# A change to a kernel

A Trainium2 kernel in raw Bass. Each change is traced through the code before it is run; then its result is given, and at the end why.

## The inputs

From the reference program:

~~~python
kernel_name = 'mk_adaln_d1_jaxref_r4_297c4b'
~~~

The reference program's inputs, by name, type and shape:

~~~text
L0_attn_hidden_states: float32 [2, 2048, 256]
L0_attn_ln_gamma: float32 [256]
L0_attn_ln_beta: float32 [256]
L0_attn_W_qkv: float32 [768, 256]
L0_attn_b_qkv: float32 [768]
L0_attn_W_out: float32 [256, 256]
L0_attn_b_out: float32 [256]
L0_ffn_gate_w: float32 [8, 256]
L0_ffn_gate_b: float32 [8]
L0_ffn_w1: float32 [8, 256, 256]
L0_ffn_b1: float32 [8, 256]
L0_ffn_w2: float32 [8, 256, 256]
L0_ffn_b2: float32 [8, 256]
L0_ffn_w3: float32 [8, 256, 256]
L0_ffn_b3: float32 [8, 256]
L0_c: float32 [2, 256]
L0_wmod: float32 [256, 1536]
~~~

## The kernel

This version passes the check below. Parts that the changes do not touch are left out, as marked.

~~~python
import concourse.bass as bass
from concourse import mybir
from contextlib import ExitStack
P = 128
B, S, H = 2, 2048, 256
HEADS, HD = 16, 16
EXPERTS = 8
EPS = 1e-5
FLOOR = 0.25
KC = H // P
CHUNK = 512
CHUNKS = S // CHUNK
TILES = CHUNK // P
STILES = S // P
HEADROWS = B * HEADS
PARTS = 3
TERMS = 6
TROWS = TERMS * HD
# ... lines 19 to 33 stand in the diff
    def sb(name, shape, dt=f32):
        return ctx.enter_context(nc.sbuf_tensor(name, shape, dt))
    def sem(name):
        return ctx.enter_context(nc.semaphore(name))
    with ctx:
        q_parts = nc.dram_tensor("q_parts", [PARTS, HEADROWS * HD, S], bf16, kind="Internal").ap()
        k_parts = nc.dram_tensor("k_parts", [PARTS, HEADROWS * HD, S], bf16, kind="Internal").ap()
        xs = sb("xs", [P, B, STILES, H])
        cs = sb("cs", [P, NCOLS])
        rs = sb("rs", [P, NROWS])
# ... lines 44 to 50 stand in the diff
        idf = sb("idf", [P, P])
# ... lines 52 to 89 stand in the diff
            return small[:, at[0] - n:at[0]]
        stats = [piece(TILES * 6).rearrange("p (t n) -> p t n", n=6) for _ in range(B)]
        mv = [piece(TILES * 2).rearrange("p (t n) -> p t n", n=2) for _ in range(B)]
# ... lines 93 to 106 stand in the diff
        gcw = [piece(32).rearrange("p (t e) -> p t e", e=EXPERTS) for _ in range(B)]
        g1 = [piece(4) for _ in range(B)]
        rec = [piece(4) for _ in range(B)]
        gidx = [sb(f"gidx{b}", [P, TILES, 8], u32) for b in range(B)]
# ... lines 111 to 125 stand in the diff
        wmod_in = sem("wmod_in")
        sig_done = sem("sig_done")
# ... lines 128 to 130 left out
        fixed_done = sem("fixed_done")
        dve_step = sem("dve_step")
# ... lines 133 to 149 left out
        scores_mm = sem("scores_mm")
        max_done = sem("max_done")
        top_done = sem("top_done")
        m_parts = sem("m_parts")
        mt_mm = sem("mt_mm")
        mt_copied = sem("mt_copied")
        m_in = [sem(f"m_in{s}") for s in range(2)]
        st_mm = sem("st_mm")
        exp_done = sem("exp_done")
        pv_mm = sem("pv_mm")
        acc_out = sem("acc_out")
        ctx_mm = sem("ctx_mm")
        ctx_done = sem("ctx_done")
        c_copied = sem("c_copied")
        ct_mm = sem("ct_mm")
# ... lines 165 to 169 left out
        ht_ready = sem("ht_ready")
# ... lines 171 to 173 left out
        cw_ready = sem("cw_ready")
        cwt_mm = sem("cwt_mm")
# ... lines 176 to 194 stand in the diff
            eng.nop(nofuse=True)
        def on_two(ap, n):
            return ap.unsqueeze(1).to_broadcast([P, n, ap.shape[1]])
        block = ctx.enter_context(nc.Block())
        @block.sync
        def _(sp):
            sp.dma_start(cs[:, :], cols).then_inc(cols_in, 16)
            sp.dma_start(wm, wmod.rearrange("(k p) n -> p k n", p=P)).then_inc(wmod_in, 16)
            xv = x.rearrange("b (t p) f -> p b t f", p=P)
            for c in range(CHUNKS):
                for b in range(B):
                    t = ds(c * TILES, TILES)
                    sp.dma_start(xs[:, b, t, :], xv[:, b, t, :]).then_inc(x_in, 16)
            sp.dma_start(rs[:, :], rows).then_inc(const_in, 16)
# ... lines 209 to 235 left out
            def steps(i, first, last):
                for s in range(2):
                    if not (last and s == 1):
                        if not (first and s == 0):
                            sp.wait_ge(st_mm, (i * 2 + s) * (CHUNKS * STILES))
# ... lines 241 to 245 left out
                        load_m(n + 1, (c + 1) % 2, (s + (c + 1) // CHUNKS) % 2, (c + 1) % CHUNKS)
            steps(0, True, False)
# ... lines 248 to 267 stand in the diff
        def _(pe):
            mm = nc.tensor.matmul
# ... lines 270 to 285 left out
            with pe.Fori(0, CHUNKS) as c:
# ... lines 287 to 295 left out
                for b in range(B):
# ... lines 297 to 304 left out
                    for u in range(2):
                        if b:
                            pe.wait_ge(v_ready, c * (2 * B) + (u + 1))
                        for t in (2 * u, 2 * u + 1):
                            for k in range(KC):
                                last = mm(ps[:, 6 + u, (t % 2) * H:(t % 2 + 1) * H],
                                          xn_t[:, b, k, t * P:(t + 1) * P], wqkv[:, k, 2 * H:3 * H],
                                          start=(k == 0), stop=(k == KC - 1))
# ... lines 313 to 325 stand in the diff
                                    idb[:, :]).then_inc(mt_mm, 1)
            def pv(n, s, q):
                pe.wait_ge(exp_done, n * STILES + 4 * (q + 1))
                if q == 0 and not (isinstance(n, int) and n == 0):
                    pe.wait_ge(acc_out, n)
                for j in range(4):
                    k = 4 * q + j
                    last = mm(ps[32 * j:32 * (j + 1), ACC, :], vs[:, s, k, :], prob[:, k, :],
# ... lines 334 to 342 stand in the diff
                    for c in range(CHUNKS):
                        n = i * (2 * CHUNKS) + (s * CHUNKS + c)
                        step0 = first and s == 0 and c == 0
# ... lines 346 to 350 left out
                            pe.wait_ge(head_in[s2], (i + (s + 1) // 2 + 1) * (HEAD_DMAS * 16))
                        pe.wait_ge(m_in[c % 2], (i * CHUNKS + (s * CHUNKS + c) // 2 + 1) * (PARTS * 16))
# ... lines 353 to 361 stand in the diff
                                    scores(n + 2, s2, c2, k)
                            if q == 0:
                                if not step0:
# ... lines 365 to 367 left out
                            if q == 1 and not (last and s == 1 and c == CHUNKS - 1):
                                if not (first and s == 0 and c < 2):
                                    pe.wait_ge(ctx_done, n - 1)
                                m_transpose(n + 1, (c + 1) % 2)
                            if q == QUADS - 1 and not step0:
                                if not (last and s == 1 and c == CHUNKS - 1):
                                    pe.wait_ge(mt_copied, n + 2)
# ... lines 375 to 381 stand in the diff
            for n in range(2):
                for u in range(STILES):
                    scores(n, 0, n, u)
            m_transpose(0, 0)
            pe.wait_ge(mt_copied, 1)
# ... lines 387 to 391 left out
            pe.wait_ge(ctx_done, STEPS - 1)
            ctx_out(STEPS - 1, 1)
            with pe.Fori(0, CHUNKS) as c:
# ... lines 395 to 432 left out
                for b in range(B):
                    pe.wait_ge(cw_ready, c * B + (b + 1))
                    if b:
                        pe.wait_ge(cwt_ready, c * B + b)
# ... lines 437 to 439 left out
                    pe.wait_ge(cwt_ready, c * B + (b + 1))
                    if b:
# ... lines 442 to 478 stand in the diff
            act.wait_ge(cols_in, 16)
            nc.scalar.activation(sig, cs[:, C_COND:C_COND + 4], ACT.Exp, scale=-1.0).then_inc(sig_done, 1)
            act.wait_ge(const_in, CONSTS)
            with act.Fori(0, CHUNKS) as c:
# ... lines 483 to 485 left out
                for b in range(B):
                    act.wait_ge(xt_mm, c * B + (b + 1))
                    for k in range(KC):
                        nc.scalar.activation(xn_t[:, b, k, :], ps[:, k, :], ACT.Identity,
                                             scale=cs[:, C_LNG + k:C_LNG + k + 1],
                                             bias=cs[:, C_LNB + k:C_LNB + k + 1]).then_inc(xn_ready, 1)
                for b in range(B):
                    for o in range(4):
# ... lines 494 to 496 left out
                        bias = cs[:, C_BQK + o:C_BQK + o + 1]
                        nc.scalar.activation(qk_f[:, o, :], ps[:, 2 + o, :], ACT.Identity, bias=bias)
                        nc.scalar.activation(parts[:, b, o, 0, :], ps[:, 2 + o, :], ACT.Identity,
# ... lines 500 to 506 stand in the diff
                        n = i * (2 * CHUNKS) + (s * CHUNKS + c)
                        step0 = first and s == 0 and c == 0
                        for k in range(STILES):
# ... lines 510 to 523 stand in the diff
            steps(HEADROWS // 2 - 1, False, True)
            act.wait_ge(ctx_mm, STEPS - 2)
            acc_copy(STEPS - 1, 1)
            act.wait_ge(ctx_done, STEPS)
            with act.Fori(0, CHUNKS) as c:
                for b in range(B):
                    nc.scalar.activation(c_tile[b].rearrange("p t (h d) -> p h t d", d=HD),
                                         ctx_h[:, b, :, ds(c * TILES, TILES), :], ACT.Copy).then_inc(c_copied, 1)
                for b in range(B):
                    act.wait_ge(ct_mm, c * B + (b + 1))
                    for k in range(KC):
                        nc.scalar.activation(ctx_t[b][:, k, :], ps[:, k, :], ACT.Copy).then_inc(ct_ready, 1)
                for b in range(B):
                    act.wait_ge(var_ready, c * B + (2 * B * CHUNKS + b + 1))
                    nc.scalar.activation(std[b], var[b], ACT.Sqrt).then_inc(std_ready, 1)
                for b in range(B):
# ... lines 540 to 568 stand in the diff
            count = [0]
            def step(ins):
                ins.then_inc(dve_step, 1)
                count[0] += 1
                dve.wait_ge(dve_step, count[0])
            v.memset(vs[:, :, :, :], 0.0).then_inc(dve_step, 1)
            v.memset(k6[96:128, :, :], 1.0)
# ... lines 576 to 583 stand in the diff
            for k in range(KC):
                v.tensor_copy(cond_b[:, k], silu[:, k * B:(k + 1) * B].unsqueeze(2).to_broadcast([P, B, P])
# ... lines 586 to 604 left out
            LN = 7
# ... lines 606 to 628 left out
            base = count[0]
            per = B * (2 * LN + 4 * 2)
            with dve.Fori(0, CHUNKS) as c:
# ... lines 632 to 646 left out
                for b in range(B):
                    for o in range(4):
                        at = at0 + (2 * B * LN + (4 * b + o) * 2)
# ... lines 650 to 655 left out
                        v.tensor_tensor(parts[:, b, o, 2, :], rest[:, o % 2, :], parts[:, b, o, 1, :],
                                        ALU.subtract).then_inc(parts_ready, 1)
# ... lines 658 to 668 left out
            base += per * CHUNKS
            def maximum(n, par, o):
# ... lines 671 to 678 stand in the diff
                    dve.wait_ge(m_parts, n - 1)
                v.tensor_reduce(mtop[par], mx[par], AX.X, ALU.max).then_inc(top_done, 1)
            def context(n, at, par):
                dve.wait_ge(ctx_mm, n + 1)
                v.reciprocal(rec[par], ctx_ps[:, :, HD]).then_inc(dve_step, 1)
                dve.wait_ge(dve_step, at + 1)
                v.tensor_tensor(ctx_q[:, ds(n * TILES, TILES), :], ctx_ps[:, :, 0:HD],
                                rec[par].unsqueeze(2).to_broadcast([P, TILES, HD]),
                                ALU.mult).then_inc(ctx_done, 1)
            def steps(i, first, last):
                for s in range(2):
                    for c in range(CHUNKS):
                        n = i * (2 * CHUNKS) + (s * CHUNKS + c)
# ... lines 692 to 715 stand in the diff
            steps(HEADROWS // 2 - 1, False, True)
# ... lines 717 to 723 stand in the diff
                def link(ins, apart=False):
                    ins.then_inc(dve_step, 1)
                    k0[0] += 1
                    if apart:
                        wait_apart(dve, dve_step, at0 + k0[0])
                    else:
                        dve.wait_ge(dve_step, at0 + k0[0])
                for b in range(B):
# ... lines 732 to 738 left out
                    xt = xs[:, b, ds(c * TILES, TILES), :]
# ... lines 740 to 742 left out
                    k0[0] += LN
                    for t in range(TILES):
# ... lines 745 to 750 stand in the diff
                                         on_two(rs[:, R_GB:R_GB + EXPERTS], TILES), ALU.add))
                    link(v.tensor_reduce(g1[b], gl[b], AX.X, ALU.max))
                    v.tensor_tensor(gl[b], gl[b], g1[b].unsqueeze(2).to_broadcast([P, TILES, EXPERTS]),
                                    ALU.subtract).then_inc(gl_ready, 1)
                for b in range(B):
# ... lines 756 to 769 left out
                    link(v.tensor_tensor(gcw[b], gcw[b], gp[b][:, :, 0:1].to_broadcast(wide), ALU.mult))
                    link(v.tensor_tensor(gtop[b], iota, gidf[b][:, :, 1:2].to_broadcast(wide), ALU.is_equal))
                    link(v.tensor_tensor(gtop[b], gtop[b], gp[b][:, :, 1:2].to_broadcast(wide), ALU.mult))
# ... lines 773 to 815 stand in the diff
            pool.wait_ge(mod_done, 1)
            with pool.Fori(0, CHUNKS) as c:
                per = 3 * B
                for b in range(B):
                    h = h_tile[:, b]
                    pool.wait_ge(ln1_done, c * B + (b + 1))
                    g.tensor_tensor(h, h, on_two(mod[:, b, M_CA], TILES), ALU.mult).then_inc(pool_step, 1)
                    pool.wait_ge(pool_step, c * per + (b + 1))
                    g.tensor_tensor(h, h, on_two(mod[:, b, M_SA], TILES), ALU.add).then_inc(h_ready, 1)
                for b in range(B):
                    pool.wait_ge(h_ready, c * B + (b + 1))
                    at = c * per + (B + 2 * b)
                    r = xr_tile[:, b]
                    xt = xs[:, b, ds(c * TILES, TILES), :]
                    g.tensor_tensor(r, h_tile[:, b], on_two(mod[:, b, M_GA], TILES), ALU.mult).then_inc(pool_step, 1)
                    pool.wait_ge(pool_step, at + 1)
                    g.tensor_tensor(r, r, on_two(gabo[:, b], TILES), ALU.add).then_inc(pool_step, 1)
                    pool.wait_ge(pool_step, at + 2)
                    g.tensor_tensor(xt, xt, r, ALU.add).then_inc(xr_done, 1)
            base = 3 * B * CHUNKS
# ... lines 836 to 841 stand in the diff
                if not fresh:
                    pool.wait_ge(mt_mm, n - 1)
                wait_apart(pool, top_done, n + 1)
                pa = mparts[par]
                g.tensor_scalar(mneg, mtop[par], -1.0, None, ALU.mult).then_inc(pool_step, 1)
                wait_apart(pool, pool_step, at + 1)
                g.tensor_copy(pa[:, 0, :], mneg).then_inc(pool_step, 1)
                pool.wait_ge(pool_step, at + 2)
                g.tensor_tensor(mres, mneg, pa[:, 0, :], ALU.subtract).then_inc(pool_step, 1)
                wait_apart(pool, pool_step, at + 3)
                g.tensor_copy(pa[:, 1, :], mres).then_inc(pool_step, 1)
                pool.wait_ge(pool_step, at + 4)
                g.tensor_tensor(mres2, mres, pa[:, 1, :], ALU.subtract).then_inc(pool_step, 1)
                wait_apart(pool, pool_step, at + 5)
                g.tensor_copy(pa[:, 2, :], mres2).then_inc(m_parts, 1)
            def steps(i, first, last):
                for s in range(2):
                    for c in range(CHUNKS):
                        n = i * (2 * CHUNKS) + (s * CHUNKS + c)
                        if c == 1 and not (last and s == 1):
                            if not (first and s == 0):
                                wait_apart(pool, pv_mm, (i * 2 + s) * (CHUNKS * QUADS))
# ... lines 864 to 877 stand in the diff
    from concourse import bacc
    from concourse.bass_utils import run_bass_kernel_spmd
    a = {n.replace("L0_", ""): np.asarray(v) for n, v in inputs.items()}
    def columns(v):
        return v.reshape(-1, KC, P).transpose(2, 0, 1).reshape(P, -1)
# ... lines 883 to 891 stand in the diff
    eye = np.eye(P, dtype=np.float32)
# ... lines 893 to 905 left out
~~~

## The check

Each version is built for the chip and then run in the instruction-level simulator with its race detector on. The run must end, and the outputs must be finite and agree with the reference within bounds. A version can fail by a data race, a semaphore race, a deadlock, NaN or inf, wrong values, a read of memory that it has not written, or a refusal by the build. The simulator fills memory that was never written with NaN and refuses most reads of bytes that still belong to an earlier tile.

## Change 1, to the kernel above

~~~diff
--- before.py
+++ after.py
@@ -19,15 +19,15 @@
 HEAD_DMAS = 2 * TERMS
 VW = 32
 C_COND, C_BQK, C_LNG, C_LNB = 0, 4, 8, 10
-C_B1, C_B2 = 12, 28
+C_EB = 12
 C_IOTA, C_SEL = 44, 52
-NCOLS = 52 + HD + 1
+NCOLS = 52 + HD + 2
 R_BV, R_BO, R_GB = 0, H, 2 * H
 NROWS = 2 * H + EXPERTS
 SA, CA, GA, SB_, CB, GB = range(6)
 M_CA, M_SA, M_GA, M_GB = range(4)
 def build(nc, x, cols, rows, wmod, wqkv_t, wout_t, gate_t, w1, w2, w3, b3, ident, ident_b, out):
-    f32, bf16, u32 = mybir.dt.float32, mybir.dt.bfloat16, mybir.dt.uint32
+    f32, f32r, bf16, u32 = mybir.dt.float32, mybir.dt.float32r, mybir.dt.bfloat16, mybir.dt.uint32
     ALU, ACT, AX = mybir.AluOpType, mybir.ActivationFunctionType, mybir.AxisListType
     ds = bass.ds
     ctx = ExitStack()
@@ -44,7 +44,6 @@
         mod = sb("mod", [P, B, 4, H])
         gabo = sb("gabo", [P, B, H])
         modc = sb("modc", [P, 2, KC, B])
-        wqkv = sb("wqkv", [P, KC, 3 * H])
         wout = sb("wout", [P, KC, H])
         gatew = sb("gatew", [P, KC, EXPERTS])
         b3s = sb("b3s", [EXPERTS, H])
@@ -52,38 +51,9 @@
         idb = sb("idb", [P, P], bf16)
         cw = sb("cw", [P, B, STILES, EXPERTS])
         small = sb("small", [P, 512])
-        vall = sb("vall", [P, HEADROWS * STILES * HD])
-        call = sb("call", [P, HEADROWS * STILES * HD])
-        pall = sb("pall", [P, STILES * CHUNK])
-        wreg = sb("wreg", [P, KC * 6 * H])
-        q6 = sb("q6", [P, 2, S], bf16)
-        k6 = sb("k6", [P, 2, S], bf16)
-        vs = sb("vs", [P, 2, STILES, VW])
-        acc_sb = sb("acc_sb", [P, 2, CHUNK])
+        raw = sb("raw", [P, 3, KC, H])
+        exb = sb("exb", [P, 2, 2 * KC])
         t3 = sb("t3", [P, 4 * TILES * H])
-        v_heads = vall[:, :].rearrange("p (g t d) -> p g t d", t=STILES, d=HD)
-        h_t = vall[:, :].rearrange("p (k b s) -> p k b s", k=KC, b=B)
-        ctx_q = call[:, :].rearrange("p (n d) -> p n d", d=HD)
-        ctx_h = call[:, :].rearrange("p (b h t d) -> p b h t d", b=B, h=HEADS, d=HD)
-        s1 = call[:, :].rearrange("p (u b n) -> p u b n", u=4, b=B)
-        h_tile = s1[:, 0].rearrange("p b (t f) -> p b t f", f=H)
-        y_tile = s1[:, 1].rearrange("p b (t f) -> p b t f", f=H)
-        xn_t = s1[:, 2].rearrange("p b (k s) -> p b k s", k=KC)
-        xr_tile = s1[:, 3].rearrange("p b (t f) -> p b t f", f=H)
-        qk_f = pall[:, 0:4 * CHUNK].rearrange("p (o s) -> p o s", o=4)
-        parts = pall[:, 4 * CHUNK:].bitcast(bf16).rearrange("p (b o r s) -> p b o r s", b=B, o=4, r=PARTS)
-        rest = acc_sb
-        prob = pall[:, :].rearrange("p (k s) -> p k s", s=CHUNK)
-        acc = pall[:, :].rearrange("p (b t f) -> p b t f", b=B, f=H)
-        wm = wreg[:, :].rearrange("p (k n) -> p k n", k=KC)
-        wx = wreg[:, :].rearrange("p (s l k n) -> p s l k n", s=2, l=3, k=KC)
-        hid = call[:, 0:8 * CHUNK].rearrange("p (l b k s) -> p l b k s", l=2, b=B, k=KC)
-        o_tile = call[:, 8 * CHUNK:12 * CHUNK].rearrange("p (b t f) -> p b t f", b=B, f=H)
-        t3v = t3[:, :].rearrange("p (u n) -> p u n", u=4)
-        c_tile = [t3v[:, b].rearrange("p (t f) -> p t f", f=H) for b in range(B)]
-        z_tile = [t3v[:, 2 + b].rearrange("p (t f) -> p t f", f=H) for b in range(B)]
-        ctx_t = [acc_sb[:, :, :], vs[:, :, :, :].rearrange("p a t w -> p a (t w)")]
-        hc_t = [r[:, 0, :].bitcast(f32).rearrange("p (k s) -> p k s", k=KC) for r in (q6, k6)]
         at = [0]
         def piece(n):
             at[0] += n
@@ -93,14 +63,14 @@
         rstd = [piece(TILES) for _ in range(B)]
         var = [piece(TILES) for _ in range(B)]
         std = [piece(TILES) for _ in range(B)]
-        mx = [piece(8).rearrange("p (t n) -> p t n", n=2) for _ in range(2)]
+        mx = [piece(16).rearrange("p (t n) -> p t n", n=4) for _ in range(2)]
         silu = piece(4)
         mtop = [piece(4) for _ in range(2)]
         mneg = piece(4)
         mres = piece(4)
         mres2 = piece(4)
         sig = piece(4)
-        free_at_first = piece(2)
+        free_at_first = piece(3)
         gl = [piece(32).rearrange("p (t e) -> p t e", e=EXPERTS) for _ in range(B)]
         gp = [piece(32).rearrange("p (t e) -> p t e", e=EXPERTS) for _ in range(B)]
         gtop = [piece(32).rearrange("p (t e) -> p t e", e=8) for _ in range(B)]
@@ -111,15 +81,62 @@
         gidf = [sb(f"gidf{b}", [P, TILES, 8]) for b in range(B)]
         mparts = [sb(f"mparts{n}", [P, PARTS, TILES], bf16) for n in range(2)]
         mrows = [sb(f"mrows{n}", [PARTS * TILES, P], bf16) for n in range(2)]
+        cwt = sb("cwt", [EXPERTS, CHUNK])
+        sel_r = sb("sel_r", [P, HD + 2], f32r)
+        early = ExitStack()
+        def sb_early(name, shape, dt=f32):
+            return early.enter_context(nc.sbuf_tensor(name, shape, dt))
+        vall = sb_early("vall", [P, HEADROWS * STILES * HD])
+        pall = sb_early("pall", [P, STILES * CHUNK])
+        q6 = sb_early("q6", [P, 2, S], bf16)
+        k6 = sb_early("k6", [P, 2, S], bf16)
+        vs = sb_early("vs", [P, 2, STILES, VW])
+        acc_sb = sb_early("acc_sb", [P, 2, CHUNK])
+        acc_h = sb_early("acc_h", [P, 2, CHUNK], f32r)
+        acc_l = sb_early("acc_l", [P, 2, CHUNK], f32r)
+        early.close()
+        late = ExitStack()
+        def sb_late(name, shape, dt=f32):
+            return late.enter_context(nc.sbuf_tensor(name, shape, dt))
+        ht_h = sb_late("ht_h", [P, KC, B, S], f32r)
+        ht_l = sb_late("ht_l", [P, KC, B, S], f32r)
+        wx_h = sb_late("wx_h", [P, 2, 4, KC, H], f32r)
+        wx_l = sb_late("wx_l", [P, 2, 4, KC, H], f32r)
+        with nc.sbuf_tensor("call", [P, HEADROWS * STILES * HD], f32) as call:
+            pass
+        hid_h = sb_late("hid_h", [P, 2, B, KC, CHUNK], f32r)
+        hid_l = sb_late("hid_l", [P, 2, B, KC, CHUNK], f32r)
+        late.close()
+        v_heads = vall[:, :].rearrange("p (g t d) -> p g t d", t=STILES, d=HD)
+        ctx_q = call[:, :].rearrange("p (n d) -> p n d", d=HD)
+        ctx_h = call[:, :].rearrange("p (b h t d) -> p b h t d", b=B, h=HEADS, d=HD)
+        s1 = call[:, :].rearrange("p (u b n) -> p u b n", u=4, b=B)
+        h_tile = s1[:, 0].rearrange("p b (t f) -> p b t f", f=H)
+        y_tile = s1[:, 1].rearrange("p b (t f) -> p b t f", f=H)
+        xn_t = s1[:, 2].rearrange("p b (k s) -> p b k s", k=KC)
+        xr_tile = s1[:, 3].rearrange("p b (t f) -> p b t f", f=H)
+        wm = call[:, 0:KC * 6 * H].rearrange("p (k n) -> p k n", k=KC)
+        qk_f = pall[:, 0:4 * CHUNK].rearrange("p (o s) -> p o s", o=4)
+        parts = pall[:, 4 * CHUNK:].bitcast(bf16).rearrange("p (b o r s) -> p b o r s", b=B, o=4, r=PARTS)
+        rest = acc_sb
+        prob = pall[:, :].rearrange("p (k s) -> p k s", s=CHUNK)
+        t3v = t3[:, :].rearrange("p (u n) -> p u n", u=4)
+        wqkv = t3[:, 2 * TILES * H:2 * TILES * H + KC * 3 * H].rearrange("p (k n) -> p k n", k=KC)
+        z_tile = c_tile = [t3v[:, b].rearrange("p (t f) -> p t f", f=H) for b in range(B)]
+        hc_t = ctx_t = [t3v[:, 2 + b].rearrange("p (k s) -> p k s", k=KC) for b in range(B)]
+        h_full = t3v[:, 0].rearrange("p (n s) -> p n s", n=2)
         cond_b = t3v[:, 0, 0:KC * B * P].rearrange("p (k b n) -> p k b n", k=KC, b=B)
         gtmp = t3v[:, 1, 0:2 * H].rearrange("p (a n) -> p a n", a=2)
-        cwt = [wqkv[0:EXPERTS, b, 0:CHUNK] for b in range(B)]
+        w3g = t3v[:, 1, 0:KC * H].rearrange("p (k f) -> p k f", k=KC)
         ps = ctx.enter_context(nc.psum_tensor("ps", [P, 8, CHUNK], f32))
-        MISC, ACC, ST = 7, 6, 4
+        MISC, ACC = 7, 6
+        RING = [u % 3 for u in range(15)] + [1]
+        BACK = [4, 2, 4] + [3] * 12 + [2]
+        SCORE, ST = 0, 3
         acc_ps = ps[:, ACC, :]
-        ctx_ps = ps[:, MISC, 0:TILES * (HD + 1)].rearrange("p (t n) -> p t n", t=TILES)
+        ctx_ps = ps[:, MISC, 0:TILES * (HD + 2)].rearrange("p (t n) -> p t n", t=TILES)
         mt_ps = ps[0:PARTS * TILES, MISC, 0:P // 2].bitcast(bf16)
-        sel = cs[:, C_SEL:C_SEL + HD + 1]
+        sel = cs[:, C_SEL:C_SEL + HD + 2]
         cols_in = sem("cols_in")
         const_in = sem("const_in")
         x_in = sem("x_in")
@@ -176,19 +193,21 @@
         cwt_ready = sem("cwt_ready")
         b3_mm = sem("b3_mm")
         acc_init = sem("acc_init")
-        w_in = [sem(f"w_in{s}") for s in range(2)]
-        l1_mm = sem("l1_mm")
-        l1_out = sem("l1_out")
-        l2_mm = sem("l2_mm")
-        l2_out = sem("l2_out")
+        acc_low = sem("acc_low")
+        ht_low = sem("ht_low")
+        raw_in = sem("raw_in")
+        w_step = sem("w_step")
+        w_split = sem("w_split")
+        h_mm = sem("h_mm")
+        relu_out = sem("relu_out")
+        low_out = sem("low_out")
         l3_mm = sem("l3_mm")
         l3_out = sem("l3_out")
-        o_ready = sem("o_ready")
         o_out = [sem(f"o_out{b}") for b in range(B)]
         CONSTS = 7 * 16
         STEPS = HEADROWS * CHUNKS
         QUADS = STILES // 4
-        OPS = 2 * TILES
+        OPS = 4 * TILES
         FLAT = EXPERTS * CHUNKS
         def wait_apart(eng, semaphore, value):
             eng.wait_ge(semaphore, value)
@@ -248,20 +267,19 @@
             with sp.Fori(1, HEADROWS // 2 - 1) as i:
                 steps(i, False, False)
             steps(HEADROWS // 2 - 1, False, True)
-            def load_weights(e, s):
+            def load_weights(e):
                 for l, w in enumerate((w1, w2, w3)):
-                    sp.dma_start(wx[:, s, l], w[e].rearrange("(k p) n -> p k n", p=P)).then_inc(w_in[s], 16)
-            for s in range(2):
-                load_weights(s, s)
-            with sp.Fori(1, EXPERTS // 2) as e2:
-                for s in range(2):
-                    sp.wait_ge(l3_mm, (e2 * 2 + (s - 1)) * (4 * CHUNKS))
-                    load_weights(e2 * 2 + s, s)
+                    sp.dma_start(raw[:, l], w[e].rearrange("(k p) n -> p k n", p=P)).then_inc(raw_in, 16)
+            load_weights(0)
+            with sp.Fori(1, EXPERTS) as e:
+                wait_apart(sp, w_split, e * 1)
+                load_weights(e)
             ov = out.rearrange("b (t p) f -> p b t f", p=P)
-            with sp.Fori(0, CHUNKS) as c:
-                for b in range(B):
-                    sp.wait_ge(o_ready, c * B + (b + 1))
-                    sp.dma_start(ov[:, b, ds(c * TILES, TILES), :], o_tile[:, b]).then_inc(o_out[b], 16)
+            for c in range(CHUNKS):
+                for b in range(B):
+                    sp.wait_ge(l3_out, 4 * (FLAT - CHUNKS + c + 1) + 2 * (b + 1))
+                    t = ds(c * TILES, TILES)
+                    sp.dma_start(ov[:, b, t, :], xs[:, b, t, :]).then_inc(o_out[b], 16)
             for b in range(B):
                 sp.wait_ge(o_out[b], 16 * CHUNKS)
         @block.tensor
@@ -313,13 +331,11 @@
                         last.then_inc(v_mm, 1)
             def scores(n, s, c, u):
                 t, kb = u // 4, u % 4
-                if u % 2 == 0 and not (isinstance(n, int) and 2 * OPS * n + u < 4):
-                    pe.wait_ge(max_done, n * OPS + (u // 2 - 1))
+                if not (isinstance(n, int) and n == 0 and u < 3):
+                    pe.wait_ge(max_done, n * OPS + (u - BACK[u] + 1))
                 q0 = c * CHUNK + t * P
-                last = mm(ps[:, (u % 4), :], q6[0:TROWS, s, q0:q0 + P],
-                          k6[0:TROWS, s, kb * CHUNK:(kb + 1) * CHUNK], start=True, stop=True)
-                if u % 2:
-                    last.then_inc(scores_mm, 1)
+                mm(ps[:, SCORE + RING[u], :], q6[0:TROWS, s, q0:q0 + P],
+                   k6[0:TROWS, s, kb * CHUNK:(kb + 1) * CHUNK], start=True, stop=True).then_inc(scores_mm, 1)
             def m_transpose(n, par):
                 pe.wait_ge(m_parts, n + 1)
                 nc.tensor.transpose(mt_ps, mparts[par][:, :, :].rearrange("p r t -> p (r t)"),
@@ -334,9 +350,11 @@
                               start=(q == 0), stop=(q == QUADS - 1))
                 last.then_inc(pv_mm, 1)
             def ctx_out(n, par):
-                pe.wait_ge(acc_out, n + 1)
+                pe.wait_ge(acc_low, n + 1)
                 for t in range(TILES):
-                    last = mm(ctx_ps[:, t, :], acc_sb[:, par, t * P:(t + 1) * P], sel, start=True, stop=True)
+                    mm(ctx_ps[:, t, :], acc_h[:, par, t * P:(t + 1) * P], sel_r[:, :], start=True, stop=False)
+                    last = mm(ctx_ps[:, t, :], acc_l[:, par, t * P:(t + 1) * P], sel_r[:, :],
+                              start=False, stop=True)
                 last.then_inc(ctx_mm, 1)
             def steps(i, first, last):
                 for s in range(2):
@@ -353,9 +371,9 @@
                         for q in range(QUADS):
                             for j in range(4):
                                 k = 4 * q + j
-                                if not (step0 and k < 2):
-                                    pe.wait_ge(exp_done, n * STILES + (k - 1))
-                                mm(ps[:, ST + k % 2, :], k6[0:TROWS + PARTS, s, k * P:(k + 1) * P],
+                                if not (step0 and k < 3):
+                                    pe.wait_ge(exp_done, n * STILES + (k - BACK[k] + 1))
+                                mm(ps[:, ST + RING[k], :], k6[0:TROWS + PARTS, s, k * P:(k + 1) * P],
                                    q6[0:TROWS + PARTS, s, c * CHUNK:(c + 1) * CHUNK],
                                    start=True, stop=True).then_inc(st_mm, 1)
                                 if ahead:
@@ -375,7 +393,7 @@
                                 else:
                                     pe.wait_ge(ctx_done, n - 1)
                                 ctx_out(n - 1, (c + 1) % 2)
-            pe.wait_ge(fixed_done, 1)
+            pe.wait_ge(fixed_done, 2)
             pe.wait_ge(head_in[0], HEAD_DMAS * 16)
             pe.wait_ge(v_ready, 2 * B * CHUNKS)
             pe.wait_ge(part1_ready, 4 * B * CHUNKS)
@@ -442,37 +460,43 @@
                         pe.wait_ge(acc_init, c * B + b)
                     for t in range(TILES):
                         last = mm(ps[:, 2 + t // 2, (t % 2) * H:(t % 2 + 1) * H],
-                                  cwt[b][:, t * P:(t + 1) * P], b3s[:, :], start=True, stop=True)
+                                  cwt[:, t * P:(t + 1) * P], b3s[:, :], start=True, stop=True)
                     last.then_inc(b3_mm, 1)
+            def three(o, stationary, moving):
+                n = 0
+                for k in range(KC):
+                    for a, m in ((0, 0), (1, 0), (0, 1)):
+                        last = mm(o, stationary[a](k), moving[m](k), start=(n == 0), stop=(n == 3 * KC - 1))
+                        n += 1
+                return last
+            pe.wait_ge(ht_low, B * KC * CHUNKS)
             with pe.Fori(0, EXPERTS // 2) as e2:
                 for s in range(2):
-                    wait_apart(pe, w_in[s], (e2 + 1) * (3 * 16))
+                    wait_apart(pe, w_split, e2 * 2 + (s + 1))
                     with pe.Fori(0, CHUNKS) as c:
-                        f4 = e2 * (8 * CHUNKS) + c * 4 + s * (4 * CHUNKS)
+                        f = e2 * (2 * CHUNKS) + c + s * CHUNKS
                         for b in range(B):
                             for fo in range(KC):
-                                pe.wait_ge(l2_out, f4 + (2 * b + fo + 1))
-                                for k in range(KC):
-                                    last = mm(ps[:, 2 * b + fo, :], wx[:, s, 0, k, fo * P:(fo + 1) * P],
-                                              h_t[:, k, b, ds(c * CHUNK, CHUNK)],
-                                              start=(k == 0), stop=(k == KC - 1))
-                                last.then_inc(l1_mm, 1)
+                                pe.wait_ge(relu_out, f * 8 + (2 * b + fo + 1))
+                                three(ps[:, 2 * b + fo, :],
+                                      [lambda k, w=w: w[:, s, 0, k, fo * P:(fo + 1) * P] for w in (wx_h, wx_l)],
+                                      [lambda k, h=h: h[:, k, b, ds(c * CHUNK, CHUNK)] for h in (ht_h, ht_l)]
+                                      ).then_inc(h_mm, 1)
                         for b in range(B):
-                            pe.wait_ge(l1_out, f4 + 2 * (b + 1))
+                            pe.wait_ge(low_out, f * 8 + (2 * b + 4))
                             for fo in range(KC):
-                                for k in range(KC):
-                                    last = mm(ps[:, 2 * b + fo, :], wx[:, s, 1, k, fo * P:(fo + 1) * P],
-                                              hid[:, 0, b, k, :], start=(k == 0), stop=(k == KC - 1))
-                                last.then_inc(l2_mm, 1)
+                                three(ps[:, 2 * b + fo, :],
+                                      [lambda k, w=w: w[:, s, 1, k, fo * P:(fo + 1) * P] for w in (wx_h, wx_l)],
+                                      [lambda k, h=h: h[:, 0, b, k, :] for h in (hid_h, hid_l)]).then_inc(h_mm, 1)
                         for b in range(B):
-                            pe.wait_ge(l2_out, f4 + (4 + 2 * (b + 1)))
+                            pe.wait_ge(low_out, f * 8 + (4 + 2 * b + 4))
                             for u in range(2):
-                                pe.wait_ge(l3_out, f4 + (2 * b + u + 1))
+                                pe.wait_ge(l3_out, f * 4 + (2 * b + u + 1))
                                 for t in (2 * u, 2 * u + 1):
-                                    for k in range(KC):
-                                        last = mm(ps[:, 4 + 2 * b + u, (t % 2) * H:(t % 2 + 1) * H],
-                                                  hid[:, 1, b, k, t * P:(t + 1) * P], wx[:, s, 2, k, :],
-                                                  start=(k == 0), stop=(k == KC - 1))
+                                    last = three(ps[:, 4 + 2 * b + u, (t % 2) * H:(t % 2 + 1) * H],
+                                                 [lambda k, h=h: h[:, 1, b, k, t * P:(t + 1) * P]
+                                                  for h in (hid_h, hid_l)],
+                                                 [lambda k, w=w: w[:, s, 2 + b, k, :] for w in (wx_h, wx_l)])
                                 last.then_inc(l3_mm, 1)
         @block.scalar
         def _(act):
@@ -500,7 +524,13 @@
                                              bias=bias).then_inc(part1_ready, 1)
             def acc_copy(n, par):
                 act.wait_ge(pv_mm, (n + 1) * QUADS)
-                nc.scalar.activation(acc_sb[:, par, :], acc_ps, ACT.Copy).then_inc(acc_out, 1)
+                nc.scalar.activation(acc_sb[:, par, :], acc_ps, ACT.Copy)
+                nc.scalar.activation(acc_h[:, par, :], acc_ps, ACT.Copy).then_inc(acc_out, 1)
+            def m_copy(n, par, fresh, in_place):
+                if not fresh:
+                    act.wait_ge(m_in[par], in_place)
+                act.wait_ge(mt_mm, n + 1)
+                nc.scalar.activation(mrows[par][:, :], mt_ps, ACT.Copy).then_inc(mt_copied, 1)
             def steps(i, first, last):
                 for s in range(2):
                     for c in range(CHUNKS):
@@ -510,14 +540,19 @@
                             if k % 4 == 0 and not step0:
                                 act.wait_ge(pv_mm, (n - 1) * QUADS + (k // 4 + 1))
                             act.wait_ge(st_mm, n * STILES + (k + 1))
-                            nc.scalar.activation(prob[:, k, :], ps[:, ST + k % 2, :], ACT.Exp,
+                            nc.scalar.activation(prob[:, k, :], ps[:, ST + RING[k], :], ACT.Exp,
                                                  scale=HD ** -0.5).then_inc(exp_done, 1)
                             if k == 4 and not step0:
                                 if not (first and s == 0 and c < 3):
                                     act.wait_ge(ctx_mm, n - 2)
                                 acc_copy(n - 1, (c + 1) % 2)
+                            if k == 9 and not (last and s == 1 and c == CHUNKS - 1):
+                                par = (c + 1) % 2
+                                m_copy(n + 1, par, step0, (i * CHUNKS + (s * CHUNKS + c + 1 - par) // 2)
+                                       * (PARTS * 16))
             for b in range(B):
                 act.wait_ge(parts_out[b], 16 * 4 * CHUNKS)
+            m_copy(0, 0, True, 0)
             steps(0, True, False)
             with act.Fori(1, HEADROWS // 2 - 1) as i:
                 steps(i, False, False)
@@ -540,29 +575,26 @@
                     wait_apart(act, ht_mm, c * B + (b + 1))
                     for k in range(KC):
                         args = dict(bias=modc[:, 0, k, b:b + 1], scale=modc[:, 1, k, b:b + 1])
-                        nc.scalar.activation(h_t[:, k, b, ds(c * CHUNK, CHUNK)], ps[:, 4 + k, :],
+                        nc.scalar.activation(ht_h[:, k, b, ds(c * CHUNK, CHUNK)], ps[:, 4 + k, :],
                                              ACT.Identity, **args)
                         nc.scalar.activation(hc_t[b][:, k, :], ps[:, 4 + k, :], ACT.Identity,
                                              **args).then_inc(ht_ready, 1)
                 for b in range(B):
                     act.wait_ge(gl_ready, c * B + (b + 1))
                     nc.scalar.activation(gp[b], gl[b], ACT.Exp).then_inc(ge_ready, 1)
-                for b in range(B):
-                    wait_apart(act, b3_mm, c * B + (b + 1))
-                    nc.scalar.activation(acc[:, b, ds(c * TILES, TILES), :].rearrange("p t f -> p (t f)"),
-                                         ps[:, 2:4, :].rearrange("p a n -> p (a n)"),
-                                         ACT.Copy).then_inc(acc_init, 1)
-            act.wait_ge(ct_mm, B * CHUNKS)
+            act.wait_ge(acc_init, B * CHUNKS)
             with act.Fori(0, EXPERTS // 2) as e2:
                 for s in range(2):
                     with act.Fori(0, CHUNKS) as c:
-                        f4 = e2 * (8 * CHUNKS) + c * 4 + s * (4 * CHUNKS)
-                        for b in range(B):
-                            for fo in range(KC):
-                                wait_apart(act, l1_mm, f4 + (2 * b + fo + 1))
-                                nc.scalar.activation(
-                                    hid[:, 0, b, fo, :], ps[:, 2 * b + fo, :], ACT.Relu,
-                                    bias=cs[:, ds(e2 * (2 * KC) + (C_B1 + s * KC + fo), 1)]).then_inc(l1_out, 1)
+                        f = e2 * (2 * CHUNKS) + c + s * CHUNKS
+                        for j in range(8):
+                            l, b, fo = j // 4, j // 2 % 2, j % 2
+                            bank, bias = ps[:, 2 * b + fo, :], exb[:, s, KC * l + fo:KC * l + fo + 1]
+                            act.wait_ge(h_mm, f * 8 + (j + 1))
+                            nc.scalar.activation(hid_h[:, l, b, fo, :], bank, ACT.Relu, bias=bias)
+                            act.wait_ge(low_out, f * 8 + (j + 1))
+                            nc.scalar.activation(h_full[:, j % 2, :], bank, ACT.Relu,
+                                                 bias=bias).then_inc(relu_out, 1)
         @block.vector
         def _(dve):
             v = nc.vector
@@ -576,8 +608,9 @@
             dve.wait_ge(dve_step, 1)
             count[0] = 1
             v.memset(vs[:, :, :, HD:HD + 1], 1.0).then_inc(fixed_done, 1)
+            dve.wait_ge(cols_in, 16)
+            v.tensor_copy(sel_r[:, :], sel).then_inc(fixed_done, 1)
             dve.wait_ge(sig_done, 1)
-            dve.wait_ge(cols_in, 16)
             step(v.tensor_scalar(mneg, sig, 1.0, None, ALU.add))
             step(v.reciprocal(mres, mneg))
             step(v.tensor_tensor(silu, mres, cs[:, C_COND:C_COND + 4], ALU.mult))
@@ -671,8 +704,8 @@
                 dve.wait_ge(scores_mm, n * OPS + (o + 1))
                 if o == 0 and not (isinstance(n, int) and n < 2):
                     dve.wait_ge(top_done, n - 1)
-                v.tensor_reduce(mx[par][:, o // 2, o % 2:o % 2 + 1], ps[:, 2 * (o % 2):2 * (o % 2) + 2, :],
-                                AX.XY, ALU.max).then_inc(max_done, 1)
+                v.tensor_reduce(mx[par][:, o // 4, o % 4:o % 4 + 1], ps[:, SCORE + RING[o], :],
+                                AX.X, ALU.max).then_inc(max_done, 1)
             def top(n, par, fresh):
                 dve.wait_ge(max_done, (n + 1) * OPS)
                 if not fresh:
@@ -692,24 +725,15 @@
                         for o in range(OPS):
                             if not (last and s == 1 and c >= 2):
                                 maximum(n + 2, c % 2, o)
-                            if o == 0 and not (last and s == 1 and c == CHUNKS - 1):
+                            if o == 1 and not (last and s == 1 and c == CHUNKS - 1):
                                 top(n + 1, (c + 1) % 2, first and s == 0 and c == 0)
-                            if o == 1 and not (first and s == 0 and c < 2):
+                            if o == 3 and not (first and s == 0 and c < 2):
                                 context(n - 2, n + (base - 2), c % 2)
-                            if o == 4 and not (last and s == 1 and c == CHUNKS - 1):
-                                dve.wait_ge(mt_mm, n + 2)
-                                par = (c + 1) % 2
-                                if not (first and s == 0 and c == 0):
-                                    dve.wait_ge(m_in[par], (i * CHUNKS + (s * CHUNKS + c + 1 - par) // 2)
-                                                * (PARTS * 16))
-                                v.tensor_copy(mrows[par][:, :], mt_ps).then_inc(mt_copied, 1)
             for n in range(2):
                 for o in range(OPS):
                     maximum(n, n, o)
                 if n == 0:
                     top(0, 0, True)
-            dve.wait_ge(mt_mm, 1)
-            v.tensor_copy(mrows[0][:, :], mt_ps).then_inc(mt_copied, 1)
             steps(0, True, False)
             with dve.Fori(1, HEADROWS // 2 - 1) as i:
                 steps(i, False, False)
@@ -717,7 +741,7 @@
             for n in (STEPS - 2, STEPS - 1):
                 context(n, n + base, n % 2)
             base += STEPS
-            per = B * (1 + LN + 13)
+            per = B * (1 + LN + 14)
             with dve.Fori(0, CHUNKS) as c:
                 at0 = c * per + base
                 k0 = [0]
@@ -745,6 +769,12 @@
                         last = centred(z_tile[b][:, t, :],
                                        xs[:, b, ds(c * TILES + t, 1), :].rearrange("p t f -> p (t f)"), b, t)
                     last.then_inc(z_ready, 1)
+                for b in range(B):
+                    for k in range(KC):
+                        dve.wait_ge(ht_ready, c * (B * KC) + (b * KC + k + 1))
+                        t = ds(c * CHUNK, CHUNK)
+                        v.tensor_tensor(ht_l[:, k, b, t], hc_t[b][:, k, :], ht_h[:, k, b, t].bitcast(f32),
+                                        ALU.subtract).then_inc(ht_low, 1)
                 for b in range(B):
                     dve.wait_ge(gate_mm, c * B + (b + 1))
                     link(v.tensor_tensor(gl[b], ps[:, 6, 0:TILES * EXPERTS].rearrange("p (t e) -> p t e", e=EXPERTS),
@@ -773,43 +803,41 @@
                     link(v.tensor_tensor(gcw[b], gcw[b], gtop[b], ALU.add))
                     v.tensor_copy(cw[:, b, ds(c * TILES, TILES), :], gcw[b]).then_inc(cw_ready, 1)
                     dve.wait_ge(cwt_mm, c * B + (b + 1))
-                    v.tensor_copy(cwt[b][:, :], ps[0:EXPERTS, 7, :]).then_inc(cwt_ready, 1)
+                    v.tensor_copy(cwt[:, :], ps[0:EXPERTS, 7, :]).then_inc(cwt_ready, 1)
+                    dve.wait_ge(b3_mm, c * B + (b + 1))
+                    for u in range(2):
+                        last = v.tensor_tensor(z_tile[b][:, 2 * u:2 * u + 2, :],
+                                               ps[:, 2 + u, :].rearrange("p (t f) -> p t f", f=H),
+                                               on_two(mod[:, b, M_GB], 2), ALU.mult)
+                    link(last)
+                    xt = xs[:, b, ds(c * TILES, TILES), :]
+                    v.tensor_tensor(xt, xt, z_tile[b], ALU.add).then_inc(acc_init, 1)
                 assert k0[0] == per, (k0[0], per)
             base += per * CHUNKS
             dve.wait_ge(acc_init, B * CHUNKS)
-            v.memset(free_at_first[:, 0:1], 0.0).then_inc(l2_out, 4)
+            v.memset(free_at_first[:, 0:1], 0.0).then_inc(relu_out, 4)
             v.memset(free_at_first[:, 1:2], 0.0).then_inc(l3_out, 4)
+            v.memset(free_at_first[:, 2:3], 0.0).then_inc(low_out, 2)
             with dve.Fori(0, EXPERTS // 2) as e2:
                 for s in range(2):
                     with dve.Fori(0, CHUNKS) as c:
-                        f4 = e2 * (8 * CHUNKS) + c * 4 + s * (4 * CHUNKS)
-                        for b in range(B):
-                            for fo in range(KC):
-                                dve.wait_ge(l2_mm, f4 + (2 * b + fo + 1))
-                                v.tensor_scalar(hid[:, 1, b, fo, :], ps[:, 2 * b + fo, :],
-                                                cs[:, ds(e2 * (2 * KC) + (C_B2 + s * KC + fo), 1)], 0.0,
-                                                ALU.add, ALU.max).then_inc(l2_out, 1)
+                        f = e2 * (2 * CHUNKS) + c + s * CHUNKS
+                        for j in range(8):
+                            l, b, fo = j // 4, j // 2 % 2, j % 2
+                            dve.wait_ge(relu_out, f * 8 + (4 + j + 1))
+                            v.tensor_tensor(hid_l[:, l, b, fo, :], h_full[:, j % 2, :],
+                                            hid_h[:, l, b, fo, :].bitcast(f32), ALU.subtract).then_inc(low_out, 1)
                         for b in range(B):
                             for u in range(2):
-                                dve.wait_ge(l3_mm, f4 + (2 * b + u + 1))
+                                dve.wait_ge(l3_mm, f * 4 + (2 * b + u + 1))
                                 for t in (2 * u, 2 * u + 1):
-                                    tile = acc[:, b, ds(c * TILES + t, 1), :].rearrange("p t f -> p (t f)")
+                                    tile = xs[:, b, ds(c * TILES + t, 1), :].rearrange("p t f -> p (t f)")
                                     w = cw[:, b, ds(c * TILES + t, 1), ds(e2 * 2 + s, 1)].rearrange(
                                         "p t e -> p (t e)")
                                     last = v.scalar_tensor_tensor(
                                         tile, ps[:, 4 + 2 * b + u, (t % 2) * H:(t % 2 + 1) * H], w, tile,
                                         ALU.mult, ALU.add)
                                 last.then_inc(l3_out, 1)
-            dve.wait_ge(l3_out, 4 * FLAT + 4)
-            with dve.Fori(0, CHUNKS) as c:
-                for b in range(B):
-                    a = acc[:, b, ds(c * TILES, TILES), :]
-                    v.tensor_tensor(a, a, on_two(mod[:, b, M_GB], TILES), ALU.mult).then_inc(dve_step, 1)
-                    dve.wait_ge(dve_step, c * B + (base + b + 1))
-                    v.tensor_tensor(o_tile[:, b], a, xs[:, b, ds(c * TILES, TILES), :],
-                                    ALU.add).then_inc(o_ready, 1)
-                for b in range(B):
-                    dve.wait_ge(o_out[b], (c + 1) * 16)
         @block.gpsimd
         def _(pool):
             g = nc.gpsimd
@@ -836,6 +864,12 @@
             def stage_v(gi, s):
                 g.tensor_copy(vs[:, s, :, 0:HD], v_heads[:, ds(gi, 1), :, :].rearrange(
                     "p g t d -> p (g t) d")).then_inc(v_staged, 1)
+            def acc_rest(n, par, fresh):
+                if not fresh:
+                    pool.wait_ge(ctx_mm, n - 1)
+                pool.wait_ge(acc_out, n + 1)
+                g.tensor_tensor(acc_l[:, par, :], acc_sb[:, par, :], acc_h[:, par, :].bitcast(f32),
+                                ALU.subtract).then_inc(acc_low, 1)
             STEP = 5
             def m_prepare(n, par, fresh):
                 at = n * STEP + base
@@ -864,14 +898,46 @@
                             stage_v(i * 2 + (s + 1), 1 - s)
                         if not (last and s == 1 and c == CHUNKS - 1):
                             m_prepare(n + 1, (c + 1) % 2, first and s == 0 and c == 0)
+                        if not (first and s == 0 and c == 0):
+                            acc_rest(n - 1, (c + 1) % 2, first and s == 0 and c < 3)
             pool.wait_ge(v_ready, 2 * B * CHUNKS)
-            pool.wait_ge(fixed_done, 1)
+            pool.wait_ge(fixed_done, 2)
             stage_v(0, 0)
             m_prepare(0, 0, True)
             steps(0, True, False)
             with pool.Fori(1, HEADROWS // 2 - 1) as i:
                 steps(i, False, False)
             steps(HEADROWS // 2 - 1, False, True)
+            acc_rest(STEPS - 1, 1, False)
+            def split_expert(e, s, at):
+                if not (isinstance(e, int) and e < 2):
+                    wait_apart(pool, l3_mm, (e - 1) * (4 * CHUNKS))
+                wait_apart(pool, raw_in, (e + 1) * (3 * 16))
+                g.tensor_copy(exb[:, s, :], cs[:, ds(C_EB + e * (2 * KC), 2 * KC)])
+                n = 0
+                for slot in range(2):
+                    g.tensor_copy(wx_h[:, s, slot], raw[:, slot]).then_inc(w_step, 1)
+                    wait_apart(pool, w_step, at + (n + 1))
+                    g.tensor_tensor(wx_l[:, s, slot], raw[:, slot], wx_h[:, s, slot].bitcast(f32),
+                                    ALU.subtract).then_inc(w_step, 1)
+                    n += 2
+                for b in range(B):
+                    pool.wait_ge(w_step, at + n)
+                    g.tensor_tensor(w3g, raw[:, 2], on_two(mod[:, b, M_GB], KC), ALU.mult).then_inc(w_step, 1)
+                    wait_apart(pool, w_step, at + (n + 1))
+                    g.tensor_copy(wx_h[:, s, 2 + b], w3g).then_inc(w_step, 1)
+                    pool.wait_ge(w_step, at + (n + 2))
+                    g.tensor_tensor(wx_l[:, s, 2 + b], w3g, wx_h[:, s, 2 + b].bitcast(f32),
+                                    ALU.subtract).then_inc(w_split if b else w_step, 1)
+                    n += 3
+            PER = 9
+            pool.wait_ge(ctx_done, STEPS)
+            pool.wait_ge(acc_init, B * CHUNKS)
+            for e in range(2):
+                split_expert(e, e, e * PER)
+            with pool.Fori(1, EXPERTS // 2) as e2:
+                for s in range(2):
+                    split_expert(e2 * 2 + s, s, e2 * (2 * PER) + s * PER)
 def kernel(**inputs):
     import ml_dtypes
     import numpy as np
@@ -883,9 +949,9 @@
     def repeated(v):
         return np.broadcast_to(v.reshape(1, -1), (P, v.size))
     cond = a["c"].reshape(B, KC, P).transpose(2, 1, 0).reshape(P, KC * B)
-    sel = (np.arange(P)[:, None] % VW == np.arange(HD + 1)[None, :]).astype(np.float32)
+    sel = (np.arange(P)[:, None] % VW == np.append(np.arange(HD + 1), -1)[None, :]).astype(np.float32)
     cols = np.concatenate([cond, columns(a["attn_b_qkv"][:2 * H]), columns(a["attn_ln_gamma"]),
-                           columns(a["attn_ln_beta"]), columns(a["ffn_b1"]), columns(a["ffn_b2"]),
+                           columns(a["attn_ln_beta"]), columns(np.stack([a["ffn_b1"], a["ffn_b2"]], axis=1)),
                            repeated(np.arange(EXPERTS, dtype=np.float32)), sel], axis=1)
     rows = np.concatenate([repeated(a["attn_b_qkv"][2 * H:]), repeated(a["attn_b_out"]),
                            repeated(a["ffn_gate_b"])], axis=1)
~~~

### Trace

1. The diff, hunk by hunk.
 - Constants: `C_EB = 12`, `NCOLS` 54, dtype `f32r`.
 - SBUF: `wqkv` and `wreg` go, `raw` and `exb` come, and an `early` and a `late` stack overlay each other.
 - `small`: `mx` 16 wide, `free_at_first` 3.
 - Views: `wm` in `call`; `wqkv` in `t3`; `z_tile = c_tile` (t3 rows 0, 1); `hc_t = ctx_t` (rows 2, 3); `h_full`, `w3g` in t3; one `cwt`.
 - PSUM: rings of three banks, `SCORE` 0-2 and `ST` 3-5.
 - Semaphores: `acc_low`, `ht_low`, `raw_in`, `w_step`, `w_split`, `h_mm`, `relu_out`, `low_out`.
 - sync: one expert per load, output from `xs`.
 - tensor: ring waits, split `ctx_out`, `three`.
 - scalar: `acc_copy` twice, `m_copy` moved in, `b3_mm` evacuation removed.
 - vector: 16 maxima per step, `ht_l`, b3 product into `z_tile`, sum into `xs`.
 - gpsimd: `acc_rest`, `split_expert`.
 - host: `sel` column, `b1`/`b2` interleaved.

2. Space in bytes. Early: 32768 (`vall`) + 32768 (`pall`) + 8192 + 8192 + 4096 × 4 = 98304. Late before `call`: 32768 × 2 + 16384 × 2 = 98304. So `call` (32768) starts exactly there, and `hid_h` + `hid_l` (16384 each) cover it. Overlay: 131072. The rest: xs 32768, cs 216, rs 2080, mod 8192, gabo 2048, modc 32, wout 2048, gatew 64, b3s 1024, idf 512, idb 256, cw 1024, small 2048, raw 6144, exb 32, t3 16384, gidx 256, gidf 256, mparts 48, mrows 512, cwt 2048, sel_r 72: 78064. Sum 209136 against about 208 KiB = 212992 usable, as the Trainium skill's SBUF page gives it. About 3,700 remain. The pieces of `small` end at 423 of 512. Closed.

3. Rings. `RING` is 0,1,2,…,0,1,2 for u = 0..14, then 1 for u = 15. Slot 0 at u = 0 was last used at u = 12 (back 4), u = 1 by 15 (back 2), u = 2 by 14 (back 4), u = 15 by 13 (back 2), the others back 3. `BACK` says the same. For n = 1, u = 1, the wait is `max_done` ≥ 16 + 1 - 2 + 1 = 16, which is the maximum of u = 15. Closed.

4. Bank 7 now has ACT reading `mt_ps` and DVE reading `ctx_ps`. Can they coincide? PE waits `ctx_done` ≥ n - 1 before `m_transpose(n + 1)`, so `context(n - 2)` is over. `ctx_out(n - 1)` waits `mt_copied` ≥ n + 2, so ACT's read is over before DVE's next `ctx_mm`. `m_copy` at k = 9 follows st k = 9, which PE issues after the q = 1 transpose, so no cycle. Closed.

5. Accumulators. `acc_copy(n - 1)` waits `ctx_mm` ≥ n - 2, the reader of the same parity, and `acc_low` precedes that matmul. `acc_rest` waits `acc_out` and `ctx_mm`. `sel_r` is written before `fixed_done` reaches 2, which PE awaits. The f32r operands are each written under an f32r name by ACT, DVE or Pool. No contradiction.

6. Expert loop. `split_expert`: w_step increments 4 + 3 + 2 = 9 = `PER`; `pool.wait_ge(w_step, at + n)` has n = 4, then 7, both met. `load_weights(e)` waits `w_split` ≥ e, so `raw` is free. `relu_out` starts at 4, `low_out` at 2: for j = 0 ACT waits `low_out` ≥ 1, for j = 2 ≥ 3, the subtract of j = 0, which frees `h_full` half 0. PE's layer 2 for b = 0 waits ≥ 4, the first two subtracts. Closed.

7. The shared t3 rows. In the loop over chunks `z_tile[b]` and `c_tile[b]` are now one buffer. Who writes it? ACT, first thing in each trip: `nc.scalar.activation(c_tile[b]..., ctx_h..., ACT.Copy).then_inc(c_copied, 1)`, with no wait in front inside the loop. DVE writes the layer norm into it, then, late in the trip, `v.tensor_tensor(z_tile[b][:, 2 * u:2 * u + 2, :], ps[:, 2 + u, :]..., ALU.mult)`, and reads it in `v.tensor_tensor(xt, xt, z_tile[b], ALU.add).then_inc(acc_init, 1)`.
 Question: does ACT in trip c + 1 wait for DVE's late use in trip c?

8. Trip c = 0. ACT ends with `act.wait_ge(gl_ready, c * B + (b + 1))`, values 1 and 2, and the two Exps into `gp`. The former last block, `wait_apart(act, b3_mm, ...)` with the copy into `acc`, is removed. `act.wait_ge(acc_init, B * CHUNKS)` stands after the loop, at the outer indentation.
 DVE raises `gl_ready` to 2 at the end of its gate loop. Only then does its next loop over b run the top-two steps, `cw_ready`, the wait on `cwt_mm`, `cwt_ready`, the wait on `b3_mm` ≥ 1, the product into `z_tile[0]` and the addition.
 So ACT, after `gl_ready` = 2 and its Exps, enters c = 1 and writes `c_tile[0]` and `c_tile[1]` at once. DVE of c = 0 still has the products into rows 0 and 1 to write and read back.

9. Could another wait cover it? The scalar block around the loop is printed in full: between `act.Fori` and `c_tile` there is only `for b in range(B)`. The hunk with the loop's end shows every line from `ht_mm` on. A DVE wait on `c_copied` of the next trip would be no help, since ACT's write must follow DVE's read. Before the change rows 0, 1 (`c_tile`) and 2, 3 (`z_tile`) were separate, so ACT running ahead did no harm. The engines have separate instruction streams joined only by semaphores, as the Trainium skill's overview states. Nothing orders the pair: write against write, and write against DVE's read. The values suffer too: DVE's product can overwrite the context before PE transposes it.

10. Remaining aliases. `hc_t`/`ctx_t`: DVE's `ht_l` subtraction and the gate matmul both come before `gl_ready`, which ACT awaits before the next `ctx_t`. The single `cwt`: DVE waits `b3_mm` of b = 0 before writing b = 1. `h_full` and `w3g` wait for all of `acc_init`. These close. `wm` in `call` shares bytes with `h_tile` and `y_tile`; its last reads stand in lines left out, so no claim is made.

11. Weighing. Space, rings, bank 7 and the expert pipeline hold on the printed lines. The scalar engine's `c_tile` write in trips 1 to 3 is unordered with the vector engine's b3 product in the trip before, on the same bytes, on every schedule, since no semaphore joins them. The forecast is a data race in SBUF, reported before the wrong values reach the output.

Verdict before the run: it fails with a data race (chance of passing: 5 in 100).

### Result

The version failed with a data race.

~~~text
RaceCondition: Single-core race (core 0)
WRITE(t3) without proper synchronization with prior op WRITE(t3) which is Activation instruction #2548, but this WRITE is only synchronized with Activation instructions through #2546.
Prior Instruction I-5303 : ACT Activation out=[dt.float32@t3_set:[[4096, 128], [16, 16], [256, 4], [1, 16]]] in=[dt.float32@call_set:R[Activation_tmp_5301][[8192, 128], [256, 16], [1, 64]], 0, 1, 0] func=ActivationFunctionType.Copy  update:S[c_copied]++1
Current Instruction I-7577 : DVE TensorTensor wait:S[b3_mm]>=R[DVE_tmp_7286] out=[dt.float32@t3_set:[[4096, 128], [1, 512]]] in=[dt.float32@ps_set+1024:[[4096, 128], [1, 512]], dt.float32@mod_set+768:[[2048, 128], [0, 2], [1, 256]]] op=AluOpType.mult 
~~~

## Trying a fix

Step 8 found it: I-5303 is ACT's `c_tile[0]` copy for trip c + 1, and I-7577 is DVE's product into `z_tile[0]` for trip c, both at the start of `t3`. `b3_mm` orders DVE only through Activation #2546, not #2548. ACT must await both `acc_init` increments in every trip.

~~~diff
--- before.py
+++ after.py
@@ -583,4 +583,5 @@
                     act.wait_ge(gl_ready, c * B + (b + 1))
                     nc.scalar.activation(gp[b], gl[b], ACT.Exp).then_inc(ge_ready, 1)
+                act.wait_ge(acc_init, c * B + B)
             act.wait_ge(acc_init, B * CHUNKS)
             with act.Fori(0, EXPERTS // 2) as e2:
~~~

DVE raises `acc_init` after reading each `z_tile[b]`, so the count B per trip puts ACT's next `c_tile` writes after both uses. From ACT, DVE's remaining work needs only the two Exps that ACT has already issued, so no cycle appears. ACT's next `c_copied` also follows DVE's reads of banks 2 and 3 again. No space or DVE count changes. The remaining risk is an expert-phase fault that this race hid, in the split weights or their numerics. Chance of passing: 86 in 100.

The patched version passed the check.

The run confirms that the added wait removes the reported race and that no fault behind it stops the check; the patched version was not run on a chip. The patch cures the fault and keeps the shared rows. It gives up the overlap of the scalar engine's next context copies with the vector engine's late work in each trip. The wait left after the loop is now redundant.

## Why change 1 failed

The rule is that a buffer shared across trips needs an order from its last use in one trip to its first write in the next. It comes from the separate instruction streams of the engines. In the passing kernel `z_tile` had its own rows, `t3v[:, 2 + b]`.

A chip would be exposed too (not run): the Trainium skill's architecture page says engines run in parallel and unsynchronized access to one memory is a real hazard.

The trace in hindsight. The forecast was right. Steps 7 to 9 decided it, and they hold.

Steps 1 and 2 hold a slip: `NCOLS = 52 + HD + 2` is 70 with `HD` 16, not 54, so `cs` takes 280 bytes, not 216. The space is 78128 + 131072 = 209200 bytes and about 3,600 remain, so the conclusion that it fits stands. Other recounts agree: 423 of 512 in `small`, `max_done` ≥ 16 for n = 1, u = 1, and 4 + 3 + 2 = 9 increments of `w_step` per expert, besides one of `w_split`.

Step 10 leaves `wm` open because its readers are left out. The patched version passed with one added wait, so the simulator found no fault in the space, ring, bank 7 and expert-loop changes.

To carry over. When two buffers that lived in separate rows are merged inside a loop, check that the first write in the next trip is ordered after the last use, read or write, in the previous trip, above all where the same change removes the closing wait of the engine that writes first.
